# Software-pipelined raw-Bass kernel for the gated block: per-token head attention, then ternary-weight FFN, with hand-placed semaphores on five engines

A Trainium2 kernel in raw Bass, reviewed for correctness before it was run.

## The reference

~~~python
import numpy as np
import jax
import jax.numpy as jnp
def _softmax(x, axis=-1):
    return jax.nn.softmax(x, axis=axis)
def _gelu(x):
    return jax.nn.gelu(x, approximate=True)
def _silu(x):
    return jax.nn.silu(x)
def _sigmoid(x):
    return jax.nn.sigmoid(x)
def _layernorm(x, axis=-1, eps=1e-05):
    m = jnp.mean(x, axis=axis, keepdims=True)
    v = jnp.var(x, axis=axis, keepdims=True)
    return (x - m) / jnp.sqrt(v + eps)
def _scatter_add(tgt, idx, src, axis=0):
    return tgt.at[idx].add(src)
def _segment_sum(src, seg, n):
    return jax.ops.segment_sum(src, seg, n)
kernel_name = 'mk_flamingo_gated_d1_seqx_r8_9c1302'
def setup_inputs(seed: int=0):
    np.random.seed(seed)
    _w = jnp.asarray
    def _rec_inputs():
        import jax
        import jax.numpy as jnp
        _rk = jax.random.key(seed)
        x = -0.000125 + 0.9999 * jax.random.normal(jax.random.fold_in(_rk, 1), (16, 64, 256), jnp.float32)
        _lenS = 64 - jax.random.randint(jax.random.fold_in(_rk, 7), (16,), 0, max(1, 64 // 4) + 1, jnp.int32)
        _lenS2 = 64 - jax.random.randint(jax.random.fold_in(_rk, 8), (16,), 0, max(1, 64 // 4) + 1, jnp.int32)
        _ctx_2048P = jax.random.normal(jax.random.fold_in(_rk, 11), (16, 16, 256), jnp.float32)
        _ctx_2048c = jax.random.dirichlet(jax.random.fold_in(_rk, 511), 0.3 * jnp.ones((16,), jnp.float32), (16, 64))
        _ctx_2048t = jnp.einsum('bsk,bkd->bsd', _ctx_2048c, _ctx_2048P)
        _ctx_2048t = _ctx_2048t * jax.lax.rsqrt(jnp.mean(jnp.square(_ctx_2048t)) + 1e-12) * 0.953939
        ctx_2048 = -1.52775e-05 + 0.999936 * (_ctx_2048t + 0.3 * jax.random.normal(jax.random.fold_in(_rk, 611), (16, 64, 256), jnp.float32))
        _g = jax.random.normal(jax.random.fold_in(_rk, 9001), (2, 1), jnp.float32)
        _g = jnp.sign(_g) * jnp.maximum(jnp.abs(_g), 1.0) + (_g == 0) * 1.0
        g_xattn = _g[0]
        g_ffn = _g[1]
        return (x, ctx_2048, g_xattn, g_ffn)
    x, ctx_2048, g_xattn, g_ffn = _rec_inputs()
    def _L0_xattn_setup():
        import jax, jax.numpy as jnp
        import numpy as np
        B, S, D, H = (4, 512, 256, 16)
        HD = D // H
        key = jax.random.key(seed)
        ks = jax.random.split(key, 12)
        sc = 1.0 / np.sqrt(D)
        inp = {'q': jax.random.normal(ks[0], (B, S, D), jnp.float32), 'k': jax.random.normal(ks[1], (B, S, D), jnp.float32), 'v': jax.random.normal(ks[2], (B, S, D), jnp.float32), 'Wq': jax.random.normal(ks[3], (D, D), jnp.float32) * sc, 'bq': jnp.zeros((D,), jnp.float32), 'Wk': jax.random.normal(ks[4], (D, D), jnp.float32) * sc, 'bk': jnp.zeros((D,), jnp.float32), 'Wv': jax.random.normal(ks[5], (D, D), jnp.float32) * sc, 'bv': jnp.zeros((D,), jnp.float32), 'Wo': jax.random.normal(ks[6], (D, D), jnp.float32) * sc, 'bo': jnp.zeros((D,), jnp.float32)}
        return inp
    _L0_xattn_all = _L0_xattn_setup()
    _L0_xattn_in = {k: v for k, v in _L0_xattn_all.items() if k in ('Wq', 'bq', 'Wk', 'bk', 'Wv', 'bv', 'Wo', 'bo')}
    del _L0_xattn_all
    def _L0_ffn_setup():
        import jax, jax.numpy as jnp
        import numpy as np
        EPS = 1e-05
        def activation_quant(x):
            scale = 127.0 / jnp.clip(jnp.max(jnp.abs(x), axis=-1, keepdims=True), EPS, None)
            xq = jnp.clip(jnp.round(x * scale), -128.0, 127.0) / scale
            return x + jax.lax.stop_gradient(xq - x)
        def weight_quant(w):
            scale = 1.0 / jnp.clip(jnp.mean(jnp.abs(w)), EPS, None)
            wq = jnp.clip(jnp.round(w * scale), -1.0, 1.0) / scale
            return w + jax.lax.stop_gradient(wq - w)
        def bitlinear(x, w):
            return jnp.einsum('bsd,od->bso', activation_quant(x), weight_quant(w))
        key = jax.random.key(seed)
        k1, k2, k3 = jax.random.split(key, 3)
        dim, inner = (256, 1024)
        x = jax.random.normal(k1, (4, 256, dim), dtype=jnp.float32)
        w1 = jax.random.normal(k2, (inner, dim), dtype=jnp.float32) * dim ** (-0.5)
        w2 = jax.random.normal(k3, (dim, inner), dtype=jnp.float32) * inner ** (-0.5)
        return {'x': x, 'w1': w1, 'w2': w2}
    _L0_ffn_all = _L0_ffn_setup()
    _L0_ffn_in = {k: v for k, v in _L0_ffn_all.items() if k in ('w1', 'w2')}
    del _L0_ffn_all
    return {'x': x, 'ctx_2048': ctx_2048, 'g_xattn': g_xattn, 'g_ffn': g_ffn, 'L0_xattn_Wq': _L0_xattn_in['Wq'], 'L0_xattn_bq': _L0_xattn_in['bq'], 'L0_xattn_Wk': _L0_xattn_in['Wk'], 'L0_xattn_bk': _L0_xattn_in['bk'], 'L0_xattn_Wv': _L0_xattn_in['Wv'], 'L0_xattn_bv': _L0_xattn_in['bv'], 'L0_xattn_Wo': _L0_xattn_in['Wo'], 'L0_xattn_bo': _L0_xattn_in['bo'], 'L0_ffn_w1': _L0_ffn_in['w1'], 'L0_ffn_w2': _L0_ffn_in['w2']}
def reference(x, ctx_2048, g_xattn, g_ffn, L0_xattn_Wq, L0_xattn_bq, L0_xattn_Wk, L0_xattn_bk, L0_xattn_Wv, L0_xattn_bv, L0_xattn_Wo, L0_xattn_bo, L0_ffn_w1, L0_ffn_w2):
    import jax
    import jax.numpy as jnp
    def _L0_xattn_ref(q, k, v, Wq, bq, Wk, bk, Wv, bv, Wo, bo):
        import jax, jax.numpy as jnp
        import numpy as np
        B, S, D, H = (4, 512, 256, 16)
        HD = D // H
        bs, sl, nf = q.shape
        Q = (q @ Wq.T + bq).reshape(bs, sl, H, HD)
        K = (k @ Wk.T + bk).reshape(bs, sl, H, HD)
        V = (v @ Wv.T + bv).reshape(bs, sl, H, HD)
        score = jnp.einsum('bshd,bsgd->bshg', Q, K)
        weight = jax.nn.softmax(score, axis=-1)
        attn = jnp.einsum('bshg,bsgd->bshd', weight, V).reshape(bs, sl, nf)
        return attn @ Wo.T + bo
    def _L0_ffn_ref(x, w1, w2):
        import jax, jax.numpy as jnp
        import numpy as np
        EPS = 1e-05
        def activation_quant(x):
            scale = 127.0 / jnp.clip(jnp.max(jnp.abs(x), axis=-1, keepdims=True), EPS, None)
            xq = jnp.clip(jnp.round(x * scale), -128.0, 127.0) / scale
            return x + jax.lax.stop_gradient(xq - x)
        def weight_quant(w):
            scale = 1.0 / jnp.clip(jnp.mean(jnp.abs(w)), EPS, None)
            wq = jnp.clip(jnp.round(w * scale), -1.0, 1.0) / scale
            return w + jax.lax.stop_gradient(wq - w)
        def bitlinear(x, w):
            return jnp.einsum('bsd,od->bso', activation_quant(x), weight_quant(w))
        h = bitlinear(x, w1)
        h = jax.nn.relu(h)
        return bitlinear(h, w2)
    x = x + jnp.tanh(g_xattn[0]) * _L0_xattn_ref(_layernorm(x, axis=-1), ctx_2048, ctx_2048, L0_xattn_Wq, L0_xattn_bq, L0_xattn_Wk, L0_xattn_bk, L0_xattn_Wv, L0_xattn_bv, L0_xattn_Wo, L0_xattn_bo)
    x = x + jnp.tanh(g_ffn[0]) * _L0_ffn_ref(_layernorm(x, axis=-1), L0_ffn_w1, L0_ffn_w2)
    return x
_drawn_inputs = setup_inputs
def setup_inputs(seed=0):
    import zlib
    import numpy as np
    out = dict(_drawn_inputs(seed))
    spreads = {'L0_xattn_bq': (0.0, 0.1),
     'L0_xattn_bk': (0.0, 0.1),
     'L0_xattn_bv': (0.0, 0.1),
     'L0_xattn_bo': (0.0, 0.1)}
    factors = {}
    for name, (base, spread) in spreads.items():
        noise = np.random.default_rng([zlib.crc32(name.encode()), seed]).standard_normal(out[name].shape)
        drawn = base * np.exp(spread * noise) if base else spread * noise
        out[name] = jnp.asarray(drawn.astype(out[name].dtype))
    for name, factor in factors.items():
        out[name] = (out[name] * factor).astype(out[name].dtype)
    return out
~~~

## The kernel

A first version; none has passed the check yet.

The kernel computes the block over eight 128-token tiles as a three-stage software pipeline. Stage `a` does layernorm, projections and scores, `b` does attention output, residual and second layernorm, and `c` does the quantised FFN. Head attention packs two tokens into each 32x32 block, with a parity mask carried in two extra features, so that small tiled matmuls and 32x32 Vector transposes cover it. Weight quantisation is done once on the chip and tucked between the first two pipeline steps so that it overlaps with attention work. Each engine runs its own loop, and semaphore counts are derived from the step number.

~~~python
from contextlib import ExitStack
import numpy as np
import concourse.bass as bass
from concourse import mybir
P = 128
H = 16
HD = 16
NQ = 4
NC = 4
NB = NQ * NC
BW = 32
EPS = 1e-5
MASKED = -float(2 ** 100)
ROUND = 1.5 * 2 ** 23
ALU = mybir.AluOpType
ACT = mybir.ActivationFunctionType
AX = mybir.AxisListType
F32 = mybir.dt.float32
BF16 = mybir.dt.bfloat16
def constants():
    c = np.zeros((P, P + 4), np.float32)
    c[:, :P] = np.eye(P)
    odd = np.arange(P) % 2
    c[:, P] = 1 - odd
    c[:, P + 1] = odd
    c[:, P + 2] = MASKED * odd
    c[:, P + 3] = MASKED * (1 - odd)
    return c
def build(nc, x, ctxT, g, wqT, wkT, wvT, woT, bq, bk, bv, bo, w1T, w2T, consts, out):
    NT, _, D = x.shape
    KC = D // P
    F = w1T.shape[1]
    FC = F // P
    NW = float(D * F)
    with ExitStack() as ctx:
        def sb(name, shape, dt=F32):
            return ctx.enter_context(nc.sbuf_tensor(name, shape, dt))
        def sem(name):
            return ctx.enter_context(nc.semaphore(name))
        cst = sb("cst", [P, P + 4])
        ident = cst[:, 0:P]
        ident_bf = sb("ident_bf", [P, P], BF16)
        ones = sb("ones", [P, P])
        neg_half = sb("neg_half", [P, 1])
        round_c = sb("round_c", [P, 1])
        wq_sb = sb("wq_sb", [P, KC, D])
        wkv_sb = sb("wkv_sb", [P, KC, 2 * D])
        wo_sb = sb("wo_sb", [P, KC, D])
        b_sb = sb("b_sb", [P, 4, D])
        tbo = sb("tbo", [P, D])
        g_sb = sb("g_sb", [P, 2])
        tg = sb("tg", [P, 2])
        w1_f = sb("w1_f", [P, KC, F])
        w2_f = sb("w2_f", [P, FC, D])
        w1_r = sb("w1_r", [P, KC, F])
        w2_r = sb("w2_r", [P, FC, D])
        w1_q = sb("w1_q", [P, KC, F], BF16)
        w2_q = sb("w2_q", [P, FC, D], BF16)
        wabs = sb("wabs", [P, 2])
        wmean = sb("wmean", [P, 2])
        wscale = sb("wscale", [P, 2])
        x_ln = sb("x_ln", [P, D])
        st1 = sb("st1", [P, 6])
        mv1 = sb("mv1", [P, 2])
        ve1 = sb("ve1", [P, 1])
        rstd1 = sb("rstd1", [P, 1])
        xn = sb("xn", [P, D])
        xnT = sb("xnT", [P, KC, P])
        ctx_sb = sb("ctx_sb", [P, KC, P])
        q_pad = sb("q_pad", [P, H, BW])
        k_pad = sb("k_pad", [P, H, BW])
        v_pad = sb("v_pad", [P, H, BW])
        q_t = sb("q_t", [P, BW, H])
        k_t = sb("k_t", [P, BW, H])
        v_t = sb("v_t", [P, BW, H])
        v_bd = sb("v_bd", [P, NB, 4 * HD])
        mx = sb("mx", [P, NB])
        sc = sb("sc", [P, NB, BW])
        ex = sb("ex", [P, NB, BW])
        den = sb("den", [P, NB])
        rden = sb("rden", [P, NB])
        pn = sb("pn", [P, NB, BW])
        p_t = sb("p_t", [P, NB, BW])
        o_tm = sb("o_tm", [64, 2, D])
        aT = sb("aT", [P, KC, P])
        x_r = sb("x_r", [P, D])
        xb = sb("xb", [P, D])
        x2 = sb("x2", [P, D])
        st2 = sb("st2", [P, 6])
        mv2 = sb("mv2", [P, 2])
        ve2 = sb("ve2", [P, 1])
        rstd2 = sb("rstd2", [P, 1])
        n2 = sb("n2", [P, D])
        am2 = sb("am2", [P, 1])
        rq2 = sb("rq2", [P, 1])
        sq2 = sb("sq2", [P, 1])
        y2 = sb("y2", [P, D])
        xq = sb("xq", [P, D], BF16)
        hs = sb("hs", [P, 1])
        x2c = sb("x2c", [P, D])
        xqT = sb("xqT", [P, KC, P], BF16)
        hmax = sb("hmax", [P, 1])
        ham = sb("ham", [P, 1])
        hrec = sb("hrec", [P, 1])
        hf = sb("hf", [P, 1])
        og = sb("og", [P, 1])
        h_sc = sb("h_sc", [P, F])
        hq = sb("hq", [P, F], BF16)
        hqT = sb("hqT", [P, FC, P], BF16)
        o_sb = sb("o_sb", [P, D])
        ps_s = ctx.enter_context(nc.psum_tensor("ps_s", [P, NQ, 512], F32))
        ps = [ctx.enter_context(nc.psum_tensor(f"ps{n}", [P, 512], F32)) for n in range(4)]
        ps_xT = ps[0][:, 0:D]
        ps_pv = ps[0][0:64, :]
        ps_aT = ps[0][:, 0:D]
        ps_q = ps[1][:, 0:D]
        ps_kv = ps[2][:, :]
        ps_vT = ps[2][:, :].rearrange("p (c q e) -> p c q e", c=NC, q=NQ)
        ps_wo = ps[2][:, 0:D]
        ps_xqT = ps[3][:, 0:KC * P // 2].bitcast(BF16)
        ps_h = [ps[1], ps[3]]
        ps_hqT = ps[3][:, :].bitcast(BF16)
        ps_y = ps[1][:, 0:D]
        ps_w = ps[3][:, 0:2]
        scores = ps_s[:, :, 0:NC * BW].rearrange("p q (c w) -> p q c w", c=NC)
        ld_c, ld_wq, ld_wkv, ld_b, ld_g = sem("ld_c"), sem("ld_wq"), sem("ld_wkv"), sem("ld_b"), sem("ld_g")
        ld_wo, ld_w1, ld_w2 = sem("ld_wo"), sem("ld_w1"), sem("ld_w2")
        ld_x, ld_ctx, ld_xr, st_out = sem("ld_x"), sem("ld_ctx"), sem("ld_xr"), sem("st_out")
        pad_zero, pads, ident_ok, ones_ok, tanh_ok, tbo_ok = (
            sem("pad_zero"), sem("pads"), sem("ident_ok"), sem("ones_ok"), sem("tanh_ok"), sem("tbo_ok"))
        wabs_ok, wsum_mm, wscaled, wrounded, wstep, wq_ok = (
            sem("wabs_ok"), sem("wsum_mm"), sem("wscaled"), sem("wrounded"), sem("wstep"), sem("wq_ok"))
        ln1_st, ln1_var, ln1_ve, rstd1_ok, xn_ok = (
            sem("ln1_st"), sem("ln1_var"), sem("ln1_ve"), sem("rstd1_ok"), sem("xn_ok"))
        xT_mm, xnT_ok, q_mm, kv_mm, q_biased, kv_biased, q_t_ok, k_t_ok, v_t_ok = (
            sem("xT_mm"), sem("xnT_ok"), sem("q_mm"), sem("kv_mm"), sem("q_biased"), sem("kv_biased"),
            sem("q_t_ok"), sem("k_t_ok"), sem("v_t_ok"))
        vT_mm, v_bd_ok, s_mm, mx_ok, sc_ok, ex_ok, den_ok, rden_ok, pn_ok, p_t_ok = (
            sem("vT_mm"), sem("v_bd_ok"), sem("s_mm"), sem("mx_ok"), sem("sc_ok"), sem("ex_ok"), sem("den_ok"),
            sem("rden_ok"), sem("pn_ok"), sem("p_t_ok"))
        pv_mm, o_tm_ok, aT_mm, aT_ok, wo_mm, xb_ok, x2_ok = (
            sem("pv_mm"), sem("o_tm_ok"), sem("aT_mm"), sem("aT_ok"), sem("wo_mm"), sem("xb_ok"), sem("x2_ok"))
        ln2_st, ln2_var, ln2_ve, rstd2_ok, n2_ok, am2_ok, rq2_ok, sq2_ok, y2_ok, xq_ok, hs_ok = (
            sem("ln2_st"), sem("ln2_var"), sem("ln2_ve"), sem("rstd2_ok"), sem("n2_ok"), sem("am2_ok"),
            sem("rq2_ok"), sem("sq2_ok"), sem("y2_ok"), sem("xq_ok"), sem("hs_ok"))
        x2c_ok, xqT_mm, xqT_ok, h_mm, hmax_ok, ham_ok, hrec_ok, hf_ok, og_ok = (
            sem("x2c_ok"), sem("xqT_mm"), sem("xqT_ok"), sem("h_mm"), sem("hmax_ok"), sem("ham_ok"),
            sem("hrec_ok"), sem("hf_ok"), sem("og_ok"))
        h_sc_ok, hq_ok, hqT_mm, hqT_ok, y_mm, o_ok = (
            sem("h_sc_ok"), sem("hq_ok"), sem("hqT_mm"), sem("hqT_ok"), sem("y_mm"), sem("o_ok"))
        def after(eng, semaphore, count):
            if not isinstance(count, int) or count > 0:
                eng.wait_ge(semaphore, count)
        def constants_in(eng):
            eng.wait_ge(ld_c, 16)
        block = ctx.enter_context(nc.Block())
        @block.sync
        def _(sp):
            sp.dma_start(x_ln[:], x[0]).then_inc(ld_x, 16)
            sp.dma_start(cst[:], consts).then_inc(ld_c, 16)
            sp.dma_start(ctx_sb[:], ctxT[0]).then_inc(ld_ctx, 16)
            sp.dma_start(wkv_sb[:, :, 0:D], wkT.rearrange("(k p) n -> p k n", p=P)).then_inc(ld_wkv, 16)
            sp.dma_start(wkv_sb[:, :, D:2 * D], wvT.rearrange("(k p) n -> p k n", p=P)).then_inc(ld_wkv, 16)
            sp.dma_start(x_r[:], x[0]).then_inc(ld_xr, 16)
            sp.dma_start(w1_f[:], w1T.rearrange("(k p) n -> p k n", p=P)).then_inc(ld_w1, 16)
            sp.dma_start(w2_f[:], w2T.rearrange("(k p) n -> p k n", p=P)).then_inc(ld_w2, 16)
            def step(i, a, b, c):
                if a and (not isinstance(i, int) or i + 1 < NT):
                    after(sp, xn_ok, i + 1)
                    sp.dma_start(x_ln[:], x[i + 1]).then_inc(ld_x, 16)
                    after(sp, kv_mm, i + 1)
                    sp.dma_start(ctx_sb[:], ctxT[i + 1]).then_inc(ld_ctx, 16)
                if b:
                    if not isinstance(i, int) or i < NT:
                        after(sp, xb_ok, i)
                        sp.dma_start(x_r[:], x[i]).then_inc(ld_xr, 16)
                if c:
                    after(sp, o_ok, i - 1)
                    sp.dma_start(out[i - 2], o_sb[:]).then_inc(st_out, 16)
            step(0, True, False, False)
            step(1, True, True, False)
            with sp.Fori(2, NT - 1) as i:
                step(i, True, True, True)
            step(NT - 1, True, True, True)
            step(NT, False, True, True)
            step(NT + 1, False, False, True)
            sp.wait_ge(st_out, 16 * NT)
        @block.gpsimd
        def _(pool):
            nc.gpsimd.memset(ones[:], 1.0).then_inc(ones_ok, 1)
            nc.gpsimd.memset(neg_half[:], -0.5).then_inc(ones_ok, 1)
            nc.gpsimd.memset(round_c[:], ROUND).then_inc(ones_ok, 1)
            nc.gpsimd.memset(v_bd[:], 0.0).then_inc(pad_zero, 1)
            pool.wait_ge(ones_ok, 3)
            pool.wait_ge(ln1_ve, 1)
            nc.gpsimd.tensor_tensor(rstd1[:], ve1[:], neg_half[:], ALU.pow).then_inc(rstd1_ok, 1)
            pool.wait_ge(ld_b, 64)
            pool.wait_ge(tanh_ok, 1)
            nc.gpsimd.tensor_tensor(tbo[:], b_sb[:, 3, :], tg[:, 0:1].to_broadcast([P, D]), ALU.mult).then_inc(tbo_ok, 1)
            def step(i, a, b, c):
                if b:
                    after(pool, tbo_ok, 1)
                    after(pool, ld_xr, i * 16)
                    after(pool, x2_ok, i - 1)
                    nc.gpsimd.tensor_tensor(xb[:], x_r[:], tbo[:], ALU.add).then_inc(xb_ok, 1)
                if a:
                    after(pool, rden_ok, i + 1)
                    after(pool, p_t_ok, i)
                    nc.gpsimd.tensor_tensor(pn[:], ex[:], rden[:].unsqueeze(2).to_broadcast([P, NB, BW]),
                                            ALU.mult).then_inc(pn_ok, 1)
                if b:
                    after(pool, ln2_ve, i)
                    after(pool, n2_ok, i - 1)
                    nc.gpsimd.tensor_tensor(rstd2[:], ve2[:], neg_half[:], ALU.pow).then_inc(rstd2_ok, 1)
                if a and (not isinstance(i, int) or i + 1 < NT):
                    after(pool, ln1_ve, i + 2)
                    nc.gpsimd.tensor_tensor(rstd1[:], ve1[:], neg_half[:], ALU.pow).then_inc(rstd1_ok, 1)
            step(0, True, False, False)
            step(1, True, True, False)
            with pool.Fori(2, NT - 1) as i:
                step(i, True, True, True)
            step(NT - 1, True, True, True)
            step(NT, False, True, True)
        @block.scalar
        def _(act):
            act.dma_start(wq_sb[:], wqT.rearrange("(k p) n -> p k n", p=P)).then_inc(ld_wq, 16)
            for n, bias in enumerate((bq, bk, bv, bo)):
                act.dma_start(b_sb[:, n, :], bias.partition_broadcast(P)).then_inc(ld_b, 16)
            act.dma_start(g_sb[:], g.partition_broadcast(P)).then_inc(ld_g, 16)
            act.dma_start(wo_sb[:], woT.rearrange("(k p) n -> p k n", p=P)).then_inc(ld_wo, 16)
            act.wait_ge(ld_g, 16)
            nc.scalar.activation(tg[:], g_sb[:], ACT.Tanh).then_inc(tanh_ok, 1)
            def weights():
                act.wait_ge(ld_w1, 16)
                nc.scalar.activation(w1_r[:], w1_f[:], ACT.Abs, accum_out=wabs[:, 0:1]).then_inc(wabs_ok, 1)
                act.wait_ge(ld_w2, 16)
                nc.scalar.activation(w2_r[:], w2_f[:], ACT.Abs, accum_out=wabs[:, 1:2]).then_inc(wabs_ok, 1)
                act.wait_ge(wscaled, 3)
                act.wait_ge(wabs_ok, 2)
                act.wait_ge(ones_ok, 3)
                nc.scalar.activation(w1_r[:], w1_f[:], ACT.Identity, bias=round_c[:], scale=wscale[:, 0:1]).then_inc(wrounded, 1)
                nc.scalar.activation(w2_r[:], w2_f[:], ACT.Identity, bias=round_c[:], scale=wscale[:, 1:2]).then_inc(wrounded, 1)
            def step(i, a, b, c):
                if a:
                    after(act, xT_mm, i + 1)
                    after(act, q_mm, i)
                    nc.scalar.activation(xnT[:].rearrange("p k t -> p (k t)"), ps_xT, ACT.Copy).then_inc(xnT_ok, 1)
                if c:
                    after(act, xqT_mm, i - 1)
                    after(act, h_mm, i - 2)
                    nc.scalar.activation(xqT[:].rearrange("p k t -> p (k t)"), ps_xqT, ACT.Copy).then_inc(xqT_ok, 1)
                    after(act, x2_ok, i - 1)
                    after(act, o_ok, i - 2)
                    nc.scalar.activation(x2c[:], x2[:], ACT.Copy).then_inc(x2c_ok, 1)
                if a:
                    after(act, vT_mm, i + 1)
                    after(act, pv_mm, i)
                    after(act, pad_zero, 1)
                    for j in range(4):
                        last = nc.scalar.activation(
                            v_bd[32 * j:32 * j + 32, :, :].rearrange("p (q c) (jj e) -> p c q jj e", q=NQ, jj=4)[:, :, :, j, :],
                            ps_vT[32 * j:32 * j + 32, :, :, 0:HD], ACT.Copy)
                    last.then_inc(v_bd_ok, 1)
                if c:
                    after(act, hf_ok, i - 1)
                    after(act, hq_ok, i - 2)
                    for n in range(2):
                        last = nc.scalar.activation(h_sc[:, 512 * n:512 * n + 512], ps_h[n][:], ACT.Relu, scale=hf[:])
                    last.then_inc(h_sc_ok, 1)
                if b:
                    after(act, aT_mm, i)
                    after(act, wo_mm, i - 1)
                    nc.scalar.activation(aT[:].rearrange("p k t -> p (k t)"), ps_aT, ACT.Copy).then_inc(aT_ok, 1)
                if a:
                    after(act, sc_ok, i + 1)
                    after(act, pn_ok, i)
                    nc.scalar.activation(ex[:], sc[:], ACT.Exp).then_inc(ex_ok, 1)
                if c:
                    after(act, hqT_mm, i - 1)
                    after(act, y_mm, i - 2)
                    nc.scalar.activation(hqT[:].rearrange("p k t -> p (k t)"), ps_hqT, ACT.Copy).then_inc(hqT_ok, 1)
            step(0, True, False, False)
            weights()
            step(1, True, True, False)
            with act.Fori(2, NT) as i:
                step(i, True, True, True)
            step(NT, False, True, True)
            step(NT + 1, False, False, True)
        @block.tensor
        def _(pe):
            pe.wait_ge(ld_c, 16)
            pe.wait_ge(ld_wq, 16)
            pe.wait_ge(ld_wkv, 32)
            def step(i, a, b, c):
                if a:
                    after(pe, xn_ok, i + 1)
                    after(pe, aT_ok, i - 1)
                    for k in range(KC):
                        last = nc.tensor.transpose(ps_xT[:, k * P:(k + 1) * P], xn[:, k * P:(k + 1) * P], ident)
                    last.then_inc(xT_mm, 1)
                if c:
                    after(pe, xq_ok, i - 1)
                    after(pe, hqT_ok, i - 2)
                    for k in range(KC):
                        last = nc.tensor.transpose(ps_xqT[:, k * P:(k + 1) * P], xq[:, k * P:(k + 1) * P], ident_bf[:])
                    last.then_inc(xqT_mm, 1)
                if a:
                    after(pe, xnT_ok, i + 1)
                    after(pe, o_ok, i - 2)
                    for k in range(KC):
                        last = nc.tensor.matmul(ps_q, xnT[:, k, :], wq_sb[:, k, :], start=(k == 0), stop=(k == KC - 1))
                    last.then_inc(q_mm, 1)
                    after(pe, ld_ctx, 16 * i + 16)
                    after(pe, x2_ok, i - 1)
                    for k in range(KC):
                        last = nc.tensor.matmul(ps_kv, ctx_sb[:, k, :], wkv_sb[:, k, :], start=(k == 0), stop=(k == KC - 1))
                    last.then_inc(kv_mm, 1)
                if b:
                    after(pe, p_t_ok, i)
                    after(pe, v_bd_ok, i)
                    if a:
                        after(pe, xnT_ok, i + 1)
                    after(pe, aT_ok, i - 1)
                    for n in range(NB):
                        last = nc.tensor.matmul(ps_pv[:, n * BW:(n + 1) * BW], v_bd[:, n, :], p_t[:, n, :], start=True, stop=True)
                    last.then_inc(pv_mm, 1)
                if c:
                    after(pe, xqT_ok, i - 1)
                    if a:
                        after(pe, q_biased, i + 1)
                    after(pe, o_ok, i - 2)
                    after(pe, wq_ok, 2)
                    for n in range(2):
                        for k in range(KC):
                            last = nc.tensor.matmul(ps_h[n][:], xqT[:, k, :], w1_q[:, k, 512 * n:512 * n + 512],
                                                    start=(k == 0), stop=(k == KC - 1))
                    last.then_inc(h_mm, 1)
                if a:
                    after(pe, v_t_ok, i + 1)
                    after(pe, kv_biased, 2 * i + 2)
                    for n in range(NC):
                        cols = v_t[:, 8 * n:8 * n + 8, :].rearrange("p t g -> p (t g)")
                        last = nc.tensor.transpose(ps[2][:, n * P:(n + 1) * P], cols, ident)
                    last.then_inc(vT_mm, 1)
                    after(pe, q_t_ok, i + 1)
                    after(pe, k_t_ok, i + 1)
                    after(pe, sc_ok, i)
                    constants_in(pe)
                    qv = q_t[:].rearrange("p (c j t) h -> p c j (t h)", c=NC, j=4)
                    kv = k_t[:].rearrange("p (c j t) h -> p c j (t h)", c=NC, j=4)
                    for n in range(NC):
                        for j in range(4):
                            for q in range(NQ):
                                r = slice(32 * q, 32 * q + 32)
                                last = nc.tensor.matmul(ps_s[32 * j:32 * j + 32, q, n * BW:(n + 1) * BW],
                                                        qv[r, n, j], kv[r, n, j], start=True, stop=True)
                    last.then_inc(s_mm, 1)
                if b:
                    after(pe, o_tm_ok, i)
                    constants_in(pe)
                    dst = ps_aT.rearrange("p (k b J l t) -> p k l J b t", k=KC, b=NB, J=2, l=2)
                    for k in range(KC):
                        for jl in range(2):
                            last = nc.tensor.transpose(dst[:, k, jl], o_tm[:, jl, k * P:(k + 1) * P], ident[0:64, 0:64])
                    last.then_inc(aT_mm, 1)
                    after(pe, aT_ok, i)
                    after(pe, ld_wo, 16)
                    if a:
                        after(pe, v_bd_ok, i + 1)
                    for k in range(KC):
                        last = nc.tensor.matmul(ps_wo, aT[:, k, :], wo_sb[:, k, :], start=(k == 0), stop=(k == KC - 1))
                    last.then_inc(wo_mm, 1)
                if c:
                    after(pe, hq_ok, i - 1)
                    after(pe, h_sc_ok, i - 1)
                    for k in range(FC):
                        last = nc.tensor.transpose(ps_hqT[:, k * P:(k + 1) * P], hq[:, k * P:(k + 1) * P], ident_bf[:])
                    last.then_inc(hqT_mm, 1)
                    after(pe, hqT_ok, i - 1)
                    for k in range(FC):
                        last = nc.tensor.matmul(ps_y, hqT[:, k, :], w2_q[:, k, :], start=(k == 0), stop=(k == FC - 1))
                    last.then_inc(y_mm, 1)
            step(0, True, False, False)
            pe.wait_ge(wabs_ok, 2)
            pe.wait_ge(ones_ok, 3)
            nc.tensor.matmul(ps_w, ones[:], wabs[:], start=True, stop=True).then_inc(wsum_mm, 1)
            step(1, True, True, False)
            with pe.Fori(2, NT) as i:
                step(i, True, True, True)
            step(NT, False, True, True)
            step(NT + 1, False, False, True)
        @block.vector
        def _(dve):
            nc.vector.memset(q_pad[:], 0.0).then_inc(pad_zero, 1)
            nc.vector.memset(k_pad[:], 0.0).then_inc(pad_zero, 1)
            nc.vector.memset(v_pad[:], 0.0).then_inc(pad_zero, 1)
            def ln1(t):
                after(dve, ld_x, 16 * t + 16)
                nc.vector.bn_stats(st1[:], x_ln[:]).then_inc(ln1_st, 1)
                after(dve, ln1_st, t + 1)
                constants_in(dve)
                nc.vector.bn_aggr(mv1[:], st1[:]).then_inc(ln1_var, 1)
                after(dve, ln1_var, t + 1)
                after(dve, rstd1_ok, t)
                nc.vector.tensor_scalar(ve1[:], mv1[:, 1:2], EPS, None, ALU.add).then_inc(ln1_ve, 1)
            def normalise1(t):
                after(dve, rstd1_ok, t + 1)
                after(dve, xT_mm, t)
                nc.vector.tensor_scalar(xn[:], x_ln[:], mv1[:, 0:1], rstd1[:], ALU.subtract, ALU.mult).then_inc(xn_ok, 1)
            ln1(0)
            normalise1(0)
            dve.wait_ge(ld_c, 16)
            dve.wait_ge(pad_zero, 3)
            nc.vector.tensor_copy(q_pad[:, :, HD:HD + 2],
                                  cst[:, P:P + 2].unsqueeze(1).to_broadcast([P, H, 2])).then_inc(pads, 1)
            nc.vector.tensor_copy(k_pad[:, :, HD:HD + 2],
                                  cst[:, P + 2:P + 4].unsqueeze(1).to_broadcast([P, H, 2])).then_inc(pads, 1)
            nc.vector.tensor_copy(ident_bf[:], ident).then_inc(ident_ok, 1)
            dve.wait_ge(ld_b, 64)
            dve.wait_ge(pads, 2)
            def heads(ap):
                return ap.rearrange("p (h d) -> p h d", h=H)
            def weights():
                dve.wait_ge(wsum_mm, 1)
                nc.vector.tensor_scalar(wmean[:], ps_w, 1.0 / NW, EPS, ALU.mult, ALU.max).then_inc(wscaled, 1)
                dve.wait_ge(wscaled, 1)
                nc.vector.reciprocal(wscale[:], wmean[:]).then_inc(wscaled, 2)
                for n, (wr, wb) in enumerate(((w1_r, w1_q), (w2_r, w2_q))):
                    dve.wait_ge(wrounded, n + 1)
                    nc.vector.tensor_scalar(wr[:], wr[:], ROUND - 1.0, ROUND + 1.0, ALU.max, ALU.min).then_inc(wstep, 1)
                    dve.wait_ge(wstep, n + 1)
                    nc.vector.tensor_scalar(wb[:], wr[:], -ROUND, None, ALU.add).then_inc(wq_ok, 1)
            def step(i, a, b, c):
                if a:
                    after(dve, q_mm, i + 1)
                    after(dve, q_t_ok, i)
                    nc.vector.tensor_tensor(q_pad[:, :, 0:HD], heads(ps_q), heads(b_sb[:, 0, :]), ALU.add).then_inc(q_biased, 1)
                    after(dve, kv_mm, i + 1)
                    after(dve, v_t_ok, i)
                    nc.vector.tensor_tensor(k_pad[:, :, 0:HD], heads(ps_kv[:, 0:D]), heads(b_sb[:, 1, :]), ALU.add).then_inc(kv_biased, 1)
                    nc.vector.tensor_tensor(v_pad[:, :, 0:HD], heads(ps_kv[:, D:2 * D]), heads(b_sb[:, 2, :]), ALU.add).then_inc(kv_biased, 1)
                    after(dve, q_biased, i + 1)
                    after(dve, s_mm, i)
                    nc.vector.transpose(q_t[:].rearrange("p t h -> p h t"), q_pad[:]).then_inc(q_t_ok, 1)
                    after(dve, kv_biased, 2 * i + 2)
                    nc.vector.transpose(k_t[:].rearrange("p t h -> p h t"), k_pad[:]).then_inc(k_t_ok, 1)
                    after(dve, vT_mm, i)
                    nc.vector.transpose(v_t[:].rearrange("p t h -> p h t"), v_pad[:]).then_inc(v_t_ok, 1)
                if b:
                    after(dve, pv_mm, i)
                    after(dve, aT_mm, i - 1)
                    nc.vector.transpose(o_tm[:].rearrange("p l (h e) -> p h l e", h=H), ps_pv.rearrange("p (b h) -> p h b", h=H)).then_inc(o_tm_ok, 1)
                if c:
                    after(dve, h_mm, i - 1)
                    nc.vector.tensor_reduce(hmax2[:, 0:1], ps_h[0][:], AX.X, ALU.max)
                    nc.vector.tensor_reduce(hmax2[:, 1:2], ps_h[1][:], AX.X, ALU.max).then_inc(hmax_ok, 1)
                    after(dve, hmax_ok, i - 1)
                    nc.vector.tensor_tensor(hmax[:], hmax2[:, 0:1], hmax2[:, 1:2], ALU.max).then_inc(hmax_ok2, 1)
                    after(dve, hmax_ok2, i - 1)
                    after(dve, hs_ok, i - 1)
                    nc.vector.tensor_scalar(ham[:], hmax[:], 0.0, hs[:], ALU.max, ALU.mult).then_inc(ham_ok, 1)
                    after(dve, ham_ok, i - 1)
                    nc.vector.tensor_scalar(ham2[:], ham[:], EPS, 1.0 / 127.0, ALU.max, ALU.mult).then_inc(ham_ok2, 1)
                    after(dve, ham_ok2, i - 1)
                    nc.vector.reciprocal(hrec[:], ham2[:]).then_inc(hrec_ok, 1)
                    after(dve, hrec_ok, i - 1)
                    after(dve, h_sc_ok, i - 2)
                    nc.vector.tensor_tensor(hf[:], hrec[:], hs[:], ALU.mult).then_inc(hf_ok, 1)
                    after(dve, o_ok, i - 2)
                    nc.vector.tensor_scalar(og[:], ham2[:], wmean[:, 1:2], tg[:, 1:2], ALU.mult, ALU.mult).then_inc(og_ok, 1)
                if a:
                    after(dve, s_mm, i + 1)
                    after(dve, sc_ok, i)
                    nc.vector.tensor_reduce(mx[:], scores, AX.X, ALU.max).then_inc(mx_ok, 1)
                if c:
                    after(dve, h_sc_ok, i - 1)
                    after(dve, hqT_mm, i - 2)
                    nc.vector.tensor_scalar(hq[:], h_sc[:], ROUND, ROUND, ALU.add, ALU.subtract).then_inc(hq_ok, 1)
                if a:
                    after(dve, mx_ok, i + 1)
                    after(dve, ex_ok, i)
                    nc.vector.tensor_tensor(sc[:].rearrange("p (q c) w -> p q c w", q=NQ), scores,
                                            mx[:].rearrange("p (q c) -> p q c", q=NQ).unsqueeze(3).to_broadcast([P, NQ, NC, BW]),
                                            ALU.subtract).then_inc(sc_ok, 1)
                    if not isinstance(i, int) or i + 1 < NT:
                        ln1(i + 1)
                if b:
                    after(dve, wo_mm, i)
                    after(dve, xb_ok, i)
                    after(dve, x2c_ok, i - 1)
                    nc.vector.scalar_tensor_tensor(out=x2[:], in0=ps_wo, scalar=tg[:, 0:1], in1=xb[:],
                                                   op0=ALU.mult, op1=ALU.add).then_inc(x2_ok, 1)
                if a:
                    after(dve, ex_ok, i + 1)
                    after(dve, rden_ok, i)
                    nc.vector.tensor_reduce(den[:], ex[:], AX.X, ALU.add).then_inc(den_ok, 1)
                    after(dve, den_ok, i + 1)
                    after(dve, pn_ok, i)
                    nc.vector.reciprocal(rden[:], den[:]).then_inc(rden_ok, 1)
                if b:
                    after(dve, x2_ok, i)
                    nc.vector.bn_stats(st2[:], x2[:]).then_inc(ln2_st, 1)
                    after(dve, ln2_st, i)
                    constants_in(dve)
                    nc.vector.bn_aggr(mv2[:], st2[:]).then_inc(ln2_var, 1)
                    after(dve, ln2_var, i)
                    after(dve, rstd2_ok, i - 1)
                    nc.vector.tensor_scalar(ve2[:], mv2[:, 1:2], EPS, None, ALU.add).then_inc(ln2_ve, 1)
                if a:
                    if not isinstance(i, int) or i + 1 < NT:
                        normalise1(i + 1)
                    after(dve, pn_ok, i + 1)
                    after(dve, pv_mm, i)
                    nc.vector.transpose(p_t[:], pn[:]).then_inc(p_t_ok, 1)
                if b:
                    after(dve, rstd2_ok, i)
                    nc.vector.tensor_scalar(n2[:], x2[:], mv2[:, 0:1], rstd2[:], ALU.subtract, ALU.mult).then_inc(n2_ok, 1)
                    after(dve, n2_ok, i)
                    nc.vector.tensor_reduce(am2[:], n2[:], AX.X, ALU.max, apply_absolute_value=True).then_inc(am2_ok, 1)
                    after(dve, am2_ok, i)
                    nc.vector.tensor_scalar(rq2[:], am2[:], EPS, 1.0 / 127.0, ALU.max, ALU.mult).then_inc(rq2_ok, 1)
                    after(dve, rq2_ok, i)
                    nc.vector.reciprocal(sq2[:], rq2[:]).then_inc(sq2_ok, 1)
                    after(dve, sq2_ok, i)
                    nc.vector.tensor_scalar(y2[:], n2[:], sq2[:], ROUND, ALU.mult, ALU.add).then_inc(y2_ok, 1)
                    if isinstance(i, int) and i == 1:
                        weights()
                    after(dve, ham_ok, i - 1)
                    after(dve, hf_ok, i - 1)
                    nc.vector.tensor_tensor(hs[:], rq2[:], wmean[:, 0:1], ALU.mult).then_inc(hs_ok, 1)
                    after(dve, y2_ok, i)
                    after(dve, xqT_mm, i - 1)
                    nc.vector.tensor_scalar(xq[:], y2[:], -ROUND, None, ALU.add).then_inc(xq_ok, 1)
                if c:
                    after(dve, y_mm, i - 1)
                    after(dve, x2c_ok, i - 1)
                    after(dve, og_ok, i - 1)
                    after(dve, st_out, 16 * (i - 2))
                    nc.vector.scalar_tensor_tensor(out=o_sb[:], in0=ps_y, scalar=og[:], in1=x2c[:],
                                                   op0=ALU.mult, op1=ALU.add).then_inc(o_ok, 1)
            hmax2 = sb("hmax2", [P, 2])
            ham2 = sb("ham2", [P, 1])
            hmax_ok2, ham_ok2 = sem("hmax_ok2"), sem("ham_ok2")
            dve.wait_ge(tanh_ok, 1)
            step(0, True, False, False)
            step(1, True, True, False)
            with dve.Fori(2, NT - 1) as i:
                step(i, True, True, True)
            step(NT - 1, True, True, True)
            step(NT, False, True, True)
            step(NT + 1, False, False, True)
def kernel(x, ctx_2048, g_xattn, g_ffn, L0_xattn_Wq, L0_xattn_bq, L0_xattn_Wk, L0_xattn_bk, L0_xattn_Wv, L0_xattn_bv,
           L0_xattn_Wo, L0_xattn_bo, L0_ffn_w1, L0_ffn_w2):
    import concourse.bacc as bacc
    from concourse.bass_utils import run_bass_kernel_spmd
    a = np.ascontiguousarray
    B, S, D = x.shape
    NT = B * S // P
    KC = D // P
    arrays = {
        "x": a(np.asarray(x).reshape(NT, P, D)),
        "ctxT": a(np.asarray(ctx_2048).reshape(NT, P, KC, P).transpose(0, 3, 2, 1)),
        "g": a(np.concatenate([np.asarray(g_xattn), np.asarray(g_ffn)])),
        "wqT": a(np.asarray(L0_xattn_Wq).T), "wkT": a(np.asarray(L0_xattn_Wk).T), "wvT": a(np.asarray(L0_xattn_Wv).T),
        "woT": a(np.asarray(L0_xattn_Wo).T),
        "bq": a(L0_xattn_bq), "bk": a(L0_xattn_bk), "bv": a(L0_xattn_bv), "bo": a(L0_xattn_bo),
        "w1T": a(np.asarray(L0_ffn_w1).T), "w2T": a(np.asarray(L0_ffn_w2).T),
        "consts": constants(),
    }
    nc = bacc.Bacc("TRN2", target_bir_lowering=False, num_devices=1)
    args = [nc.dram_tensor(f"{n}_dram", v.shape, mybir.dt.from_np(v.dtype), kind="ExternalInput").ap() for n, v in arrays.items()]
    out = nc.dram_tensor("out_dram", (NT, P, D), F32, kind="ExternalOutput").ap()
    build(nc, *args, out)
    r = run_bass_kernel_spmd(nc, [{f"{n}_dram": v for n, v in arrays.items()}], core_ids=[0])
    return r.results[0]["out_dram"].reshape(B, S, D)
~~~

## The check

The check is the build for the chip, then a run in the instruction-level simulator with its race detector on. The run must end, and the outputs must be finite and agree with the reference within bounds. The ways it can end:

A. it passes
B. a data race: two accesses to the same memory (SBUF, PSUM or DRAM) that nothing orders, a PSUM bank conflict among them
C. a semaphore race: a wait that different increments can meet, or an increment or clear that is not ordered with a wait and can change what the wait sees
D. deadlock or hang: instructions wait on each other for ever, whether the build finds the cycle, the simulator stops, or the run times out
E. NaN or inf turns up in an output or on the way
F. wrong values: finite, but they differ from the reference by more than the check allows
G. a read of memory that was never written or still holds another tile's data, or an access out of bounds
H. the build refuses the kernel: no space, an operand or instruction that the hardware rules do not allow, or a check of the builder such as low-precision accumulation
I. the chip stops the program with an error

## The review, before the run

**One-off weight quantisation against the pipeline (highest risk).** It spans three engines, so its place in each program matters.
- ScalarE runs `step(0, True, False, False)`, then `weights()`, then `step(1, True, True, False)`. Its `weights()` blocks on `act.wait_ge(wscaled, 3)`.
- `wscaled` is raised only in VectorE's `weights()`, by 1 and then by 2. VectorE calls that under `if isinstance(i, int) and i == 1`, late in the `b` part of its step 1, after `y2`.
- VectorE's step 1 opens with `after(dve, q_mm, i + 1)`, so it needs `q_mm` >= 2. Step 0 supplies only 1.
- TensorE raises the second `q_mm` in its step 1, behind `after(pe, xnT_ok, i + 1)`, so it needs `xnT_ok` >= 2.
- `xnT_ok` is raised only by the `xnT` copy in ScalarE's `step`, once per `a` step. The second one is in ScalarE's step 1, after `weights()`.

The cycle is: ScalarE waits for `wscaled` (0, needs 3), VectorE waits for `q_mm` (1, needs 2), TensorE waits for `xnT_ok` (1, needs 2), and that is ScalarE's next step. No other instruction raises any of the three. `wsum_mm` does arrive, because TensorE issues that matmul before its step 1. VectorE never reaches the code that consumes it. Pool and SP soon stall too. Timing cannot avoid this.

**What runs before the stall.**
- `x_ln`: the reload waits for `xn_ok`, and `ln1` waits for `16 * t + 16`. Safe.
- `ctx_sb`: the reload waits for `kv_mm`, one DMA in flight per semaphore. Safe.
- `ps[2]`: the K/V result is read under `kv_mm`, and the V transposes overwrite it only after `kv_biased` reaches 2. Safe.
- Scores: row group `q` writes bank `q` and column group `j` writes partitions `32j`, so two row tiles never share a bank. Reads wait for `s_mm`.
- `pad_zero` mixes three VectorE memsets with Pool's `v_bd` memset. Taken alone, `after(act, pad_zero, 1)` could be met by a VectorE memset. But VectorE has already waited for `rstd1_ok`, from a later Pool instruction, before its wait of 3, and ScalarE has already waited for `vT_mm`. All four increments therefore precede both waits, if in-order completion counts. This is fragile.
- `ident_ok` is never waited for, but `xq_ok` comes from a much later VectorE instruction.
- `wabs`: TensorE waits for `wabs_ok` 2. Safe.

**Later steps, had they run.**
- `ps[1]` rotates among Q, `ps_h[0]` and `ps_y`, under `q_biased`, `h_sc_ok` and `o_ok`. `ps[3]` rotates under `xqT_ok`, `h_sc_ok` and `hqT_ok`. Safe.
- `ps_wo` waits for `v_bd_ok`, and the next `ps_kv` waits for `x2_ok`. Safe.
- Eight output DMAs meet the final `16 * NT`, and `x_r` loads reach 128. Counts agree.

**Space and shapes.** PSUM is 4 + 4 banks, exactly full. SBUF is roughly 100 KiB per partition, and there are 83 semaphores. The token order `32q + 8c + 2j + t` holds through `v_bd`, `o_tm` and the `aT` unpacking. Two operand forms carry some build risk: the transpose from a 3-D view into the 4-D `o_tm` view, and `mx[:]` as `[P, 16]` for a `[P, 4, 4, 32]` reduction.

**Uninitialised reads.** Features 18 to 31 of the Q/K pads and the off-diagonal parts of `v_bd` are zeroed.

**Numerics.** The mask is `-2^100`, finite, and vanishes after the max is subtracted. `ROUND` gives round-to-nearest-even, and the ternary clamp at `ROUND ± 1` is right. The scale factors `hs`, `hf` and `og` recombine correctly.

**Least trust:** `act.wait_ge(wscaled, 3)` ahead of ScalarE's step 1, while its producer sits inside VectorE's step 1.

Chances: A 1%, B 3%, C 8%, D 78%, E 1%, F 1%, G 1%, H 6%, I 1%.

Forecast: D.

## The result

The version deadlocked.

~~~text
DeadlockException: Deadlock detected!
simulate(): machine quiescent with 21 timeline(s) still parked — deadlock:
  core 0 I-132: parked on SemWait { wait: SyncWait { sync_type: semaphore, id: 145, ant_name: Some("rden_ok"), wait_mode: sem_ge_imm, wait_value: Some(2), wait_reg: None }, receive_overhead_ns: 8 }
  core 0 I-209: parked on SemWait { wait: SyncWait { sync_type: semaphore, id: 120, ant_name: Some("wscaled"), wait_mode: sem_ge_imm, wait_value: Some(3), wait_reg: None }, receive_overhead_ns: 4 }
  core 0 I-392: parked on DeviceAcquire { device: Engine { engine: PE, component: WAIT_STAGE }, role: OTHER, parts: DeviceParts { mask: 65535, mode: 0 } }
  core 0 I-392: parked on SemWait { wait: SyncWait { sync_type: semaphore, id: 130, ant_name: Some("xnT_ok"), wait_mode: sem_ge_imm, wait_value: Some(2), wait_reg: None }, receive_overhead_ns: 29 }
  core 0 I-393: parked on DeviceAcquire { device: Engine { engine: PE, component: WAIT_STAGE }, role: OTHER, parts: DeviceParts { mask: 65535, mode: 0 } }
  core 0 I-395: parked on DeviceAcquire { device: Engine { engine: PE, component: WAIT_STAGE }, role: OTHER, parts: DeviceParts { mask: 65535, mode: 0 } }
  core 0 I-396: parked on DeviceAcquire { device: Engine { engine: PE, component: WAIT_STAGE }, role: OTHER, parts: DeviceParts { mask: 65535, mode: 0 } }
  core 0 I-399: parked on DeviceAcquire { device: Engine { engine: PE, component: WAIT_STAGE }, role: OTHER, parts: DeviceParts { mask: 65535, mode: 0 } }
  core 0 I-67: parked on SemWait { wait: SyncWait { sync_type: semaphore, id: 132, ant_name: Some("kv_mm"), wait_mode: sem_ge_imm, wait_value: Some(2), wait_reg: None }, receive_overhead_ns: 0 }
  core 0 I-813: parked on SemWait { wait: SyncWait { sync_type: semaphore, id: 131, ant_name: Some("q_mm"), wait_mode: sem_ge_imm, wait_value: Some(2), wait_reg: None }, receive_overhead_ns: 11 }
  Core 0: PE waits for ACT, ACT waits for DVE, DVE waits for PE.
  The program has branches, so an instruction said to be still to come may never run.
  Core 0: PE is stuck at I-392 (Matmult, kernel.py:311): xnT_ok (Sem130) is 1 and must be >= 2. ACT I-214 (Activation, kernel.py:247) would add 1, but comes 4 instructions after I-209, where ACT is stuck; 1 more instruction would add to it.
  Core 0: ACT is stuck at I-209 (EventSemaphore, just before kernel.py:241): wscaled (Sem120) is 0 and must be >= 3. DVE I-875 (TensorScalarPtr, kernel.py:425) would add 1, but comes 38 instructions after I-813, where DVE is stuck; 1 more instruction would add to it.
[cut]
~~~

## The repair

A later version passed the same check. Against the failing version:

~~~diff
--- before.py
+++ after.py
@@ -235,7 +235,7 @@
                 nc.scalar.activation(w1_r[:], w1_f[:], ACT.Abs, accum_out=wabs[:, 0:1]).then_inc(wabs_ok, 1)
                 act.wait_ge(ld_w2, 16)
                 nc.scalar.activation(w2_r[:], w2_f[:], ACT.Abs, accum_out=wabs[:, 1:2]).then_inc(wabs_ok, 1)
-                act.wait_ge(wscaled, 3)
+                act.wait_ge(wscaled, 2)
                 act.wait_ge(wabs_ok, 2)
                 act.wait_ge(ones_ok, 3)
                 nc.scalar.activation(w1_r[:], w1_f[:], ACT.Identity, bias=round_c[:], scale=wscale[:, 0:1]).then_inc(wrounded, 1)
@@ -342,10 +342,10 @@
                         cols = v_t[:, 8 * n:8 * n + 8, :].rearrange("p t g -> p (t g)")
                         last = nc.tensor.transpose(ps[2][:, n * P:(n + 1) * P], cols, ident)
                     last.then_inc(vT_mm, 1)
+                    constants_in(pe)
                     after(pe, q_t_ok, i + 1)
                     after(pe, k_t_ok, i + 1)
                     after(pe, sc_ok, i)
-                    constants_in(pe)
                     qv = q_t[:].rearrange("p (c j t) h -> p c j (t h)", c=NC, j=4)
                     kv = k_t[:].rearrange("p (c j t) h -> p c j (t h)", c=NC, j=4)
                     for n in range(NC):
@@ -356,8 +356,8 @@
                                                         qv[r, n, j], kv[r, n, j], start=True, stop=True)
                     last.then_inc(s_mm, 1)
                 if b:
+                    constants_in(pe)
                     after(pe, o_tm_ok, i)
-                    constants_in(pe)
                     dst = ps_aT.rearrange("p (k b J l t) -> p k l J b t", k=KC, b=NB, J=2, l=2)
                     for k in range(KC):
                         for jl in range(2):
@@ -394,11 +394,10 @@
             nc.vector.memset(q_pad[:], 0.0).then_inc(pad_zero, 1)
             nc.vector.memset(k_pad[:], 0.0).then_inc(pad_zero, 1)
             nc.vector.memset(v_pad[:], 0.0).then_inc(pad_zero, 1)
-            def ln1(t):
+            def ln1_stats(t):
                 after(dve, ld_x, 16 * t + 16)
                 nc.vector.bn_stats(st1[:], x_ln[:]).then_inc(ln1_st, 1)
-                after(dve, ln1_st, t + 1)
-                constants_in(dve)
+            def ln1_mean(t):
                 nc.vector.bn_aggr(mv1[:], st1[:]).then_inc(ln1_var, 1)
                 after(dve, ln1_var, t + 1)
                 after(dve, rstd1_ok, t)
@@ -407,7 +406,9 @@
                 after(dve, rstd1_ok, t + 1)
                 after(dve, xT_mm, t)
                 nc.vector.tensor_scalar(xn[:], x_ln[:], mv1[:, 0:1], rstd1[:], ALU.subtract, ALU.mult).then_inc(xn_ok, 1)
-            ln1(0)
+            ln1_stats(0)
+            dve.wait_ge(ln1_st, 1)
+            ln1_mean(0)
             normalise1(0)
             dve.wait_ge(ld_c, 16)
             dve.wait_ge(pad_zero, 3)
@@ -420,17 +421,19 @@
             dve.wait_ge(pads, 2)
             def heads(ap):
                 return ap.rearrange("p (h d) -> p h d", h=H)
-            def weights():
+            def weight_scales():
                 dve.wait_ge(wsum_mm, 1)
                 nc.vector.tensor_scalar(wmean[:], ps_w, 1.0 / NW, EPS, ALU.mult, ALU.max).then_inc(wscaled, 1)
                 dve.wait_ge(wscaled, 1)
-                nc.vector.reciprocal(wscale[:], wmean[:]).then_inc(wscaled, 2)
+                nc.vector.reciprocal(wscale[:], wmean[:]).then_inc(wscaled, 1)
+            def ternary_weights():
                 for n, (wr, wb) in enumerate(((w1_r, w1_q), (w2_r, w2_q))):
                     dve.wait_ge(wrounded, n + 1)
                     nc.vector.tensor_scalar(wr[:], wr[:], ROUND - 1.0, ROUND + 1.0, ALU.max, ALU.min).then_inc(wstep, 1)
                     dve.wait_ge(wstep, n + 1)
                     nc.vector.tensor_scalar(wb[:], wr[:], -ROUND, None, ALU.add).then_inc(wq_ok, 1)
             def step(i, a, b, c):
+                more = not isinstance(i, int) or i + 1 < NT
                 if a:
                     after(dve, q_mm, i + 1)
                     after(dve, q_t_ok, i)
@@ -482,32 +485,36 @@
                     nc.vector.tensor_tensor(sc[:].rearrange("p (q c) w -> p q c w", q=NQ), scores,
                                             mx[:].rearrange("p (q c) -> p q c", q=NQ).unsqueeze(3).to_broadcast([P, NQ, NC, BW]),
                                             ALU.subtract).then_inc(sc_ok, 1)
-                    if not isinstance(i, int) or i + 1 < NT:
-                        ln1(i + 1)
+                    if more:
+                        ln1_stats(i + 1)
+                        after(dve, ln1_st, i + 2)
                 if b:
                     after(dve, wo_mm, i)
                     after(dve, xb_ok, i)
                     after(dve, x2c_ok, i - 1)
                     nc.vector.scalar_tensor_tensor(out=x2[:], in0=ps_wo, scalar=tg[:, 0:1], in1=xb[:],
                                                    op0=ALU.mult, op1=ALU.add).then_inc(x2_ok, 1)
+                if a and more:
+                    ln1_mean(i + 1)
                 if a:
                     after(dve, ex_ok, i + 1)
                     after(dve, rden_ok, i)
                     nc.vector.tensor_reduce(den[:], ex[:], AX.X, ALU.add).then_inc(den_ok, 1)
+                if b:
+                    after(dve, x2_ok, i)
+                    nc.vector.bn_stats(st2[:], x2[:]).then_inc(ln2_st, 1)
+                    after(dve, ln2_st, i)
+                if a:
                     after(dve, den_ok, i + 1)
                     after(dve, pn_ok, i)
                     nc.vector.reciprocal(rden[:], den[:]).then_inc(rden_ok, 1)
                 if b:
-                    after(dve, x2_ok, i)
-                    nc.vector.bn_stats(st2[:], x2[:]).then_inc(ln2_st, 1)
-                    after(dve, ln2_st, i)
-                    constants_in(dve)
                     nc.vector.bn_aggr(mv2[:], st2[:]).then_inc(ln2_var, 1)
                     after(dve, ln2_var, i)
                     after(dve, rstd2_ok, i - 1)
                     nc.vector.tensor_scalar(ve2[:], mv2[:, 1:2], EPS, None, ALU.add).then_inc(ln2_ve, 1)
                 if a:
-                    if not isinstance(i, int) or i + 1 < NT:
+                    if more:
                         normalise1(i + 1)
                     after(dve, pn_ok, i + 1)
                     after(dve, pv_mm, i)
@@ -524,7 +531,7 @@
                     after(dve, sq2_ok, i)
                     nc.vector.tensor_scalar(y2[:], n2[:], sq2[:], ROUND, ALU.mult, ALU.add).then_inc(y2_ok, 1)
                     if isinstance(i, int) and i == 1:
-                        weights()
+                        ternary_weights()
                     after(dve, ham_ok, i - 1)
                     after(dve, hf_ok, i - 1)
                     nc.vector.tensor_tensor(hs[:], rq2[:], wmean[:, 0:1], ALU.mult).then_inc(hs_ok, 1)
@@ -543,6 +550,7 @@
             hmax_ok2, ham_ok2 = sem("hmax_ok2"), sem("ham_ok2")
             dve.wait_ge(tanh_ok, 1)
             step(0, True, False, False)
+            weight_scales()
             step(1, True, True, False)
             with dve.Fori(2, NT - 1) as i:
                 step(i, True, True, True)
~~~

## Which parts matter

Each of these was run through the same check:

- only the part of the repair at lines 238 to 345 (from `act.wait_ge(wscaled, 3)`) of the failing version: deadlocked, as before
- the repair without its part at lines 238 to 345 (from `act.wait_ge(wscaled, 3)`) of the failing version: deadlocked, as before
- the repair without its part at lines 493 to 504 (from `if a:`) of the failing version: deadlocked, as before

## Why

The fault is where the one-off weight scaling sits in VectorE's program, compared with where ScalarE waits for it.

Three programs matter, each taken in code order:
- **ScalarE:** `step(0, True, False, False)`, then `weights()`, which holds `act.wait_ge(wscaled, 3)`, then `step(1, True, True, False)`.
- **VectorE:** step 0, then step 1. Step 1 opens with `after(dve, q_mm, i + 1)`. Far below that, under `if isinstance(i, int) and i == 1`, stands `weights()`, the only place that raises `wscaled` (by 1, then by 2).
- **TensorE:** step 0, the `ps_w` matmul, then step 1. There `after(pe, xnT_ok, i + 1)` stands before the Q matmuls that raise `q_mm`.

Every engine can finish step 0, which leaves `xnT_ok` at 1 and `q_mm` at 1. ScalarE computes both absolute sums and TensorE can issue the `ps_w` matmul. ScalarE then parks on `wscaled`, which is 0 and must reach 3.

TensorE enters step 1. `xn_ok` is already 2, because VectorE normalises the next tile inside step 0, so the transposes can run. It parks at the Q matmul, with `xnT_ok` at 1 and 2 needed. The next `xnT_ok` increment is the copy in ScalarE's step 1, behind ScalarE's parked wait. VectorE parks at the top of step 1, needing `q_mm` at 2, and its `wscaled` producer is still ahead of it.

This is the tool's ring: "PE waits for ACT, ACT waits for DVE, DVE waits for PE". The tool places the `wscaled` producer 38 instructions after VectorE's stuck instruction. Pool's wait (`rden_ok` at 2) and SP's wait (`kv_mm` at 2) are the step 1 waits `after(pool, rden_ok, i + 1)` and `after(sp, kv_mm, i + 1)`. They are victims.

**What cures it.** The repair splits VectorE's `weights()` in two. `weight_scales()` raises `wscaled` and is called between VectorE's step 0 and step 1. Its only outside need is `wsum_mm`, which TensorE raises before its own step 1. `ternary_weights()` can stay in step 1, because its only outside need is `wrounded`, which ScalarE raises before its step 1. The ring is broken and the data dependence is kept, so this is a cure.

**The count.** The old 1 + 2 matched the old wait of 3, so the count did not cause this stall. The increment of 2 is doubtful for another reason: the Trainium skill's page "Trainium Kernel Development and Optimization" has compute semaphores increment by 1. The build let it through. The repair makes it 1 + 1 against a wait of 2. The lower increment needs the lower wait, and the lower wait alone does not open the ring:
- With only the part at lines 238 to 345, VectorE's order is unchanged and the ring stays.
- Without that part, the producers add up to 2 while ScalarE still waits for 3.

**The reordering of the layernorm steps.** The run without lines 493 to 504 also deadlocked, but this does not show that the reordering was needed. That part holds the only `ln1_mean(i + 1)` call. Without it, `ln1_ve` stays at 1. Pool's step 0 then waits for 2 in `after(pool, ln1_ve, i + 2)`, and VectorE's `normalise1(1)` waits for `rstd1_ok` at 2. By the code, that is a different stall, made by half of a coupled edit.

**Unrelated lines.** The moved or dropped `constants_in` calls wait for `ld_c`, which SP's early DMA meets without waiting for anything.

**Not settled.** The messages of the three partial runs are not printed, so their stalls are derived from code. Not run: only splitting `weights()` and calling the scaling half before step 1, with the old 1 + 2 and wait of 3. By the code this should remove the deadlock, though the increment of 2 would remain.

## On a chip

The kernel would hang on a chip as well: each engine follows its own instruction stream, and the three waits can be met only by instructions that stand behind them. This rests on the code and on the Trainium skill's page "Debugging Trainium Hangs", which lists an unsatisfiable set of semaphore waits as a cause of hangs.

## The review in hindsight

The forecast was right, and it named the ring the tool printed, with the counts that the printed message shows: `wscaled` 0 against 3, `xnT_ok` 1 against 2, and a wait of 2 on `q_mm`, whose value is not in the printed part.

The deciding step was to lay the one-off code out in each engine's own order. The review noted that ScalarE's `weights()` stands before its step 1, while VectorE calls its `weights()` "late in the `b` part of its step 1". It then asked what VectorE must pass to get there. It also checked that no other instruction raises the three semaphores and that `wsum_mm` does arrive, so the ring could not be opened from outside.

Its doubts about the shared `pad_zero` count and the two operand forms came to nothing in this check: the repair leaves those lines alone and passed.

## What to carry to other kernels

When one-off work is placed between the steps of a software pipeline, write down for each engine what stands before and after it. A producer inside step n on one engine cannot serve a wait that stands before step n on another if the first engine, before it reaches that producer, must wait for something that depends on the other's step n. Matching increments and waits does not reveal this: here 1 + 2 met a wait of 3 on paper. When testing parts of a repair, check that each part is complete in itself, because half of a split function or half of a changed count can deadlock for reasons of its own.
